# A change to a kernel

A Trainium2 kernel in raw Bass. Each change is traced through the code before it is run; then its result is given, and at the end why.

## The inputs

From the reference program:

~~~python
kernel_name = 'mk_conv_preact_d2_conv_nchw96_d9cb63'
~~~

The reference program's inputs, by name, type and shape:

~~~text
x: float32 [4, 96, 48, 48]
L0_conv_w1: float32 [192, 96]
L0_conv_b1: float32 [192]
L0_conv_w2: float32 [96, 192]
L0_conv_b2: float32 [96]
L0_conv_ln_w: float32 [96]
L0_conv_ln_b: float32 [96]
L1_conv_in_proj_w: float32 [384, 96]
L1_conv_conv_w: float32 [192, 1, 3, 3]
L1_conv_conv_b: float32 [192]
L1_conv_x_proj_w: float32 [4, 38, 192]
L1_conv_dt_proj_w: float32 [4, 192, 6]
L1_conv_dt_proj_b: float32 [4, 192]
L1_conv_A_log: float32 [4, 192, 16]
L1_conv_Ds: float32 [4, 192]
L1_conv_ln_g: float32 [192]
L1_conv_ln_b: float32 [192]
L1_conv_c1_w: float32 [384, 192, 1, 1]
L1_conv_c1_b: float32 [384]
L1_conv_bn1_g: float32 [384]
L1_conv_bn1_b: float32 [384]
L1_conv_bn1_m: float32 [384]
L1_conv_bn1_v: float32 [384]
L1_conv_c2_w: float32 [384, 1, 3, 3]
L1_conv_c2_b: float32 [384]
L1_conv_bn2_g: float32 [384]
L1_conv_bn2_b: float32 [384]
L1_conv_bn2_m: float32 [384]
L1_conv_bn2_v: float32 [384]
L1_conv_c3_w: float32 [96, 384, 1, 1]
L1_conv_c3_b: float32 [96]
L1_conv_se1_w: float32 [48, 96]
L1_conv_se1_b: float32 [48]
L1_conv_se2_w: float32 [96, 48]
L1_conv_se2_b: float32 [96]
~~~

## The kernel

This version passes the check below. Parts that the changes do not touch are left out, as marked.

~~~python
from contextlib import ExitStack
import concourse.bass as bass
from concourse import mybir
BATCH, C, H, W = 4, 96, 48, 48
L = H * W
E = 192
NSTATE = 16
RANK = 6
HALF_WIN = 6
ROWS = 8
CH = ROWS * W
NCH = L // CH
TQ_Y, TQ_X = 8, 16
KEY_Y, KEY_X = TQ_Y + 2 * HALF_WIN, TQ_X + 2 * HALF_WIN
KEYS = KEY_Y * KEY_X
KC = 4 * KEY_X
# ... lines 17 to 19 left out
PADW = W + 2
PADN = PADW * PADW
QS = 6
PC = L // 3
# ... lines 24 to 26 left out
RING = 12
# ... lines 28 to 31 left out
Y_BANK, V_BANK, C_BANK = 0, (2, 4), 6
# ... lines 33 to 37 left out
CUB_SCALE = 3 ** -0.5
LOG_MARGIN = 6e-8
NEG = -1e30
XR = 2 * RANK
def key_origin(i, j):
# ... lines 43 to 49 stand in the diff
        ("lng", 2), ("lnb", 2), ("c1b", 3), ("bn1g", 3), ("bn1b", 3), ("bn1m", 3), ("bn1v", 3),
        ("c2w", 27), ("c2b", 3), ("bn2g", 3), ("bn2b", 3), ("bn2m", 3), ("bn2v", 3),
        ("c3b", 1), ("se1b", 1), ("se2b", 1)]
BACK = [("c1a", 2 * E), ("c1bm", 2 * E), ("c3", 3 * C), ("se1", E // 4), ("se2", E // 2)]
def columns(table):
    at, out = 0, {}
# ... lines 56 to 59 left out
PCOL, PWIDTH = columns(PACK)
BCOL, BWIDTH = columns(BACK)
XPM, XPD = 128, 32 + XR
# ... lines 63 to 65 left out
        self.sem = ctx.enter_context(nc.semaphore(name))
        self.per = per
    def at(self, b, k=None):
        return b * self.per + (self.per if k is None else k)
def build(nc, x, pack, back, xpw, masks, maskq, sels, out):
    f32, bf16 = mybir.dt.float32, mybir.dt.bfloat16
    ALU, ACT, AX = mybir.AluOpType, mybir.ActivationFunctionType, mybir.AxisListType
    with ExitStack() as ctx:
        def sb(name, shape, dt=f32):
            return ctx.enter_context(nc.sbuf_tensor(name, shape, dt))
        def sig(name, per=1):
            return Signal(ctx, nc, name, per)
        PK = sb("packed_weights", [128, PWIDTH])
# ... lines 79 to 81 left out
        MQ = sb("window_query_rows", [24, 128], bf16)
        X1 = sb("x_after_layer0", [C, L])
        XS = [sb(f"scan_input_{g}", [128, L]) for g in range(3)]
        PBC = sb("b_c_split_rows", [96, 4, L], bf16)
        RD = sb("dt_and_c_rows", [128, L])
        U = sb("work", [128, 2 * RING * PC + 8 * PC + L])
        BK = sb("back_weights", [128, BWIDTH])
        SM = sb("small", [128, 128])
        CARRY = SM[:, 0:NSTATE]
        NA = sb("neg_a", [128, QS * NSTATE])
        PS = ctx.enter_context(nc.psum_tensor("psum", [128, 8, 512], f32))
        def w(name, rows=128, lo=0, n=None):
            at, width = PCOL[name]
            return PK[0:rows, at + lo:at + lo + (width - lo if n is None else n)]
        def wb(name, rows=128, lo=0, n=None):
            at, width = BCOL[name]
            return BK[0:rows, at + lo:at + lo + (width - lo if n is None else n)]
        def u(at, width=L, rows=128):
            return U[0:rows, at:at + width]
        def two_banks(bank):
            return PS[:, bank:bank + 2, :].rearrange("p a n -> p (a n)")[:, 0:PC]
# ... lines 103 to 108 left out
        def piece_at(r):
            q, i = divmod(r, 3)
            return (2 - i if q % 2 else i) * PC
        def chunked(ap):
            return ap.rearrange("p (a b) -> p a b", b=CH)
        def image(ap):
            return ap.rearrange("p (h w) -> p h w", w=W)
        def half(h):
            return slice(h * L // 2, (h + 1) * L // 2)
        def ps3(rows, h, lo=0):
            return PS[lo:lo + rows, 3 * h:3 * h + 3, 0:CH]
        def image_t(ap):
            return ap.rearrange("p (w h) -> p h w", h=H)
        def ps6(rows, lo=0):
            return PS[lo:lo + rows, 0:NCH, 0:CH]
        def ps_rows(rows, lo=0):
# ... lines 125 to 128 left out
        def one(name, rows=C, at=0):
            return w(name, rows, at, 1)
        def small(k, rows=C, n=1):
            return SM[0:rows, k:k + n]
        BN_STATS = 0
        MV, VC, DM, MG, STD, RSTD = 36, 38, 39, 40, 42, 44
        T_M8, T_NM, T_E8, T_Z, T_RZ = 46, 62, 64, 80, 116
        S1, B1C, S2, B2C, DSUM = 84, 87, 90, 93, 96
        TSUM, TMEAN, SE1, SE2, LNC = 98, 99, 100, 101, 102
        CT = 104
        EPS5, ONE, CUBB, CUBC, LEAST = 120, 121, 122, 123, 124
        XG, XN, XL, SQ, NR, DD = (k * L for k in range(6))
        HID = [3 * L, 4 * L]
        at = 6 * L
# ... lines 143 to 148 left out
        def tb(name, t, rows=128):
# ... lines 150 to 160 left out
        G = [k * PC for k in range(RING)]
        A = [(RING + k) * PC for k in range(RING)]
        top = 2 * RING * PC
        DL = [top, top + PC]
        CS = [top + 2 * PC, top + 3 * PC]
        UX = [top + 4 * PC, top + 5 * PC]
        TW, TL = top + 6 * PC, top + 7 * PC
        YS = top + 8 * PC
        XP = YS
# ... lines 170 to 180 stand in the diff
        x_in, mask_in, xpw_in, stored = (sig(n) for n in ("x_in", "masks_in", "xpw_in", "stored"))
        gn_stat, gn_mv, gn_mean, gn_mg, gn_dev, gn_vc, gn_var, gn_std, gn_rstd, xg_ready = (
            sig(n, p) for n, p in (("gn_stats", 2 * NCH), ("gn_channel", 2), ("gn_mean", 2), ("gn_mean_sb", 2),
                                   ("gn_dev", 2), ("gn_second", 2), ("gn_var", 2), ("gn_std", 2),
                                   ("gn_rstd", 2), ("gn_out", 2)))
        sq_ready, ssq_ready, nrm_ln, nrm_inv, xn_ready = (sig(n) for n in (
            "squares", "norm2_psum", "norm_ln", "norm_inv", "unit_vectors"))
        mu_ready, dev_ready, dsq_ready, lvar_ready, lvar_ln, linv, lnorm = (sig(n) for n in (
            "ln0_mean", "ln0_dev", "ln0_dev2", "ln0_var", "ln0_var_ln", "ln0_inv", "ln0_scaled"))
        q_ready, k_ready, s_ready, kt_psum, kt_sb, m8_ready, rest_ready, nm_ready, z_ready, exp_ready, exp2_ready, \
            wts_ready, rz_ready, wt_psum, wt_sb, agg_psum, agg_sb, turned_psum, enh_ready = (
                sig(n, TILES) for n in ("queries_copied", "keys_copied", "sims_psum", "keysT_psum", "keysT_sb",
# ... lines 193 to 203 left out
        pbc_in = sig("split_rows_placed", 12 * 16)
        dt_psum, dt_sb, sp_abs, sp_exp, sp_square, sp_ln, sp_quad, sp_cubic, sp_log1p, dlt_ready, cs_ready, \
            ux_ready = (sig(n, p) for n, p in (
# ... lines 207 to 210 left out
        a_ready, g_ready, gu_ready, b_full, v_ready, scanned, y_added = (
            sig(n, PIECES) for n in ("decay", "guard", "guard_dlt_x", "b_in_psum", "scan_term", "scanned", "y_added"))
        carried = sig("state_saved", QS * 2 * NSTATE)
        c_full = sig("c_in_psum", RUNS * len(BY_DVE))
        ch_dve, ch_pool = sig("c_h_vector", RUNS * len(BY_DVE)), sig("c_h_gpsimd", RUNS * len(BY_POOL))
# ... lines 216 to 226 stand in the diff
        ftap, btap = sig("conv_taps", 8), sig("conv2_taps", 16)
        fconv, bconv = sig("conv_sum", 1), sig("conv2_sum", 2)
        tmean, se1_psum, se1_ready, se2_psum, se2_ready, se_plus, out_ready = (sig(n) for n in (
            "t_mean", "se1_psum", "se1_out", "se2_psum", "se2_out", "se_factor", "out_ready"))
        settled = {e.engine: sig(f"settled_{k}") for k, e in
                   enumerate((nc.sync, nc.gpsimd, nc.scalar, nc.vector))}
        setup_v, setup_a = sig("setup_vector"), sig("setup_scalar")
# ... lines 234 to 245 left out
        def saved(b, t):
            q, rest = divmod(t, 3 * NSTATE)
            return carried.sem, carried.at(b, q * 2 * NSTATE + rest + 1)
# ... lines 249 to 252 left out
        def alone(eng, *waits):
            for signal, count in waits:
                eng.wait_ge(signal.sem, count)
            eng.sem_inc(settled[eng.engine].sem, 1)
        block = ctx.enter_context(nc.Block())
        @block.sync
        def _(sp):
            sp.dma_start(PK[:, :], pack).then_inc(loaded.sem, 16)
            sp.dma_start(SEL[:, :], sels).then_inc(loaded.sem, 16)
            sp.dma_start(MQ[:, :], maskq).then_inc(loaded.sem, 16)
            sp.dma_start(BK[:, :], back).then_inc(loaded.sem, 16)
            with sp.Fori(0, BATCH) as b:
                alone(sp, (x_free, x_free.at(b)))
                sp.dma_start(X0, x[bass.ds(b * C, C), :]).then_inc(x_in.sem, 16)
                sp.dma_start(MK, masks).then_inc(mask_in.sem, 16)
                sp.wait_ge(x1_ready.sem, x1_ready.at(b))
                sp.dma_start(u(XP, XPW), xpw).then_inc(xpw_in.sem, 16)
# ... lines 270 to 273 left out
                sp.wait_ge(hi_ready.sem, hi_ready.at(b))
                place(0, HI)
                sp.wait_ge(c_rows_ready.sem, c_rows_ready.at(b))
                sp.dma_start(CD[:, :], RD[64:128, :]).then_inc(c_saved.sem, 16)
                sp.wait_ge(mid_ready.sem, mid_ready.at(b))
                place(1, MID)
                sp.wait_ge(lo_ready.sem, lo_ready.at(b))
                place(2, LO)
                sp.wait_ge(c_saved.sem, c_saved.at(b))
                for t in range(PIECES):
# ... lines 284 to 287 left out
                    at = piece_at(r)
                    turn, k = divmod(by_pool(t), CRING)
                    if turn:
                        sp.wait_ge(ch_pool.sem, ch_pool.at(b, by_pool(t) + 1 - CRING))
                    for lo in (0, 64):
# ... lines 293 to 299 stand in the diff
        def _(pool):
            pool.sem_inc(x_free.sem, 1)
            pool.sem_inc(stored.sem, 16)
            pool.sem_inc(ready.sem, 1)
            with pool.Fori(0, BATCH) as b:
                xn_img, xg_img = image(u(XN, L, C)), image(u(XG, L, C))
                def copies(t):
                    i, j = divmod(t, NT_X)
                    ky, kx = key_origin(i, j)
                    alone(pool, *([(kt_psum, kt_psum.at(b, t - 1))] if t >= 2 else []))
# ... lines 310 to 323 left out
                nc.gpsimd.memset(u(PAD[0], 2 * PADN), 0.0).then_inc(pad_zero.sem, 1)
# ... lines 325 to 346 left out
                def after_scan(t):
                    r, n = divmod(t, NSTATE)
                    if n in BY_POOL:
# ... lines 350 to 352 left out
                        nc.gpsimd.tensor_tensor(ring(A, t), ring(G, t), CR[:, k * PC:(k + 1) * PC], ALU.mult)\
                            .then_inc(ch_pool.sem, 1)
                cubic(0)
                dlt_x(0)
                for t in range(PIECES + LEAD):
                    if t < PIECES:
# ... lines 359 to 365 stand in the diff
                alone(pool, (low_zero, low_zero.at(b, 2)))
                nc.gpsimd.memset(u(PAD2[0], 3 * PADN), 0.0).then_inc(pad2_zero.sem, 1)
        @block.scalar
        def _(act):
            f = nc.scalar.activation
            act.wait_ge(loaded.sem, LOADS)
            act.wait_ge(setup_v.sem, 1)
            f(small(CT, 128, 3), w("bn1v"), ACT.Sqrt, bias=small(EPS5, 128)).then_inc(setup_a.sem, 1)
            f(small(CT + 3, 128, 3), w("bn2v"), ACT.Sqrt, bias=small(EPS5, 128)).then_inc(setup_a.sem, 1)
            f(NA[:, :], w("alog"), ACT.Copy, scale=-1.0).then_inc(setup_a.sem, 1)
            act.wait_ge(ready.sem, CONSTS)
            act.wait_ge(setup_a.sem, 3)
            with act.Fori(0, BATCH) as b:
                def group_norm(l):
                    act.wait_ge(gn_var.sem, gn_var.at(b, l + 1))
                    f(small(STD), PS[0:C, 7, 1:2], ACT.Sqrt, bias=small(EPS5)).then_inc(gn_std.sem, 1)
                def inverse_root(dst, src, bias, ln, done):
                    f(chunked(dst), src, ACT.Ln, bias=bias).then_inc(ln.sem, 1)
                    act.wait_ge(ln.sem, ln.at(b))
                    f(dst, dst, ACT.Exp, scale=-0.5).then_inc(done.sem, 1)
                group_norm(0)
                act.wait_ge(xg_ready.sem, xg_ready.at(b, 1))
                f(u(SQ, L, C), u(XG, L, C), ACT.Square).then_inc(sq_ready.sem, 1)
# ... lines 389 to 391 left out
                f(u(SQ, L, C), u(DD, L, C), ACT.Square).then_inc(dsq_ready.sem, 1)
# ... lines 393 to 395 left out
                for t in range(TILES):
# ... lines 397 to 399 left out
                    f(nm, m8[:, 0:1], ACT.Copy, scale=-1.0).then_inc(nm_ready.sem, 1)
# ... lines 401 to 408 left out
                    f(tb("exp", t).rearrange("p (a n) -> p a n", a=2), PS[:, 2 * p:2 * p + 2, 0:KEYS // 2],
                      ACT.Exp, bias=nm).then_inc(exp_ready.sem, 1)
                    if t >= 2:
                        act.wait_ge(wt_psum.sem, wt_psum.at(b, t - 1))
                    f(tb("wts", t), tb("rest", t), ACT.Exp, bias=nm).then_inc(exp2_ready.sem, 1)
# ... lines 414 to 416 left out
                    f(tb("keysT", t, KC), PS[0:KC, 6, 0:NKC * C], ACT.Copy).then_inc(kt_sb.sem, 1)
# ... lines 418 to 438 left out
                f(image_t(XS[2][64:128, :]), image(U[64:128, ACC:ACC + L]), ACT.Silu,
                  bias=PK[64:128, PCOL["convb"][0] + 1:PCOL["convb"][0] + 2]).then_inc(xs_ready.sem, 1)
# ... lines 441 to 474 left out
                def split_mid(h):
                    act.wait_ge(r1_ready.sem, r1_ready.at(b, h + 1))
                    f(MID[:, half(h)], u(R1 + h * L // 2, L // 2), ACT.Copy).then_inc(mid_ready.sem, 1)
                for h in range(2):
                    act.wait_ge(rd_psum.sem, rd_psum.at(b, h + 1))
                    f(chunked(RD[0:XPD, half(h)]), ps3(XPD, h), ACT.Copy).then_inc(rd_ready.sem, 1)
# ... lines 481 to 492 left out
                for r in range(RUNS):
                    act.wait_ge(dlt_ready.sem, dlt_ready.at(b, r + 1))
                    act.wait_ge(cs_ready.sem, cs_ready.at(b, r + 1))
                    def decay(n):
# ... lines 497 to 500 left out
                        f(ring(A, t), u(DL[r % 2], PC), ACT.Exp, scale=NA[:, k:k + 1]).then_inc(a_ready.sem, 1)
                    def guard(n):
                        t = r * NSTATE + n
                        k = r // 3 * NSTATE + n
                        if t >= RING:
                            act.wait_ge(*product(b, t - RING))
                            if carries(t - RING):
                                old = t - RING
                                m = old % NSTATE
                                last = G[old % RING] + (0 if old // NSTATE // 3 % 2 else PC - 1)
                                act.wait_ge(scanned.sem, scanned.at(b, old + 1))
                                f(CARRY[:, m:m + 1], U[:, last:last + 1], ACT.Copy).then_inc(carried.sem, 1)
# ... lines 513 to 516 left out
                    for block_no in range(NSTATE // BLOCK):
                        parts = (guard, decay) if block_no % 2 == 0 else (decay, guard)
                        for part in parts:
# ... lines 520 to 522 left out
                                part(n)
                            if ahead and block_no == 0 and part == decay:
                                if r >= 1:
                                    raw_dt(r + 1)
                                softplus_abs(r + 1)
                            if ahead and block_no == 1 and part == decay:
# ... lines 529 to 546 stand in the diff
                        act.wait_ge(c1_psum.sem, c1_psum.at(b, 2 * k + h + 1))
                        f(interior(u(PAD2[k], PADN))[:, 3 * h:3 * h + 3], ps_rows(128)[:, 3 * h:3 * h + 3],
                          ACT.Relu, bias=small(B1C + k, 128), scale=small(S1 + k, 128)).then_inc(c1_pad.sem, 1)
                for k in range(2):
                    act.wait_ge(bconv.sem, bconv.at(b, k + 1))
                    f(u(MIX[k]), u(MIX[k]), ACT.Relu, bias=small(B2C + k, 128),
                      scale=small(S2 + k, 128)).then_inc(mix_ready.sem, 1)
                for h in range(2):
                    act.wait_ge(c2_psum.sem, c2_psum.at(b, h + 1))
                    f(chunked(u(MIX[2] + h * L // 2, L // 2)), ps3(128, h), ACT.Relu, bias=small(B2C + 2, 128),
                      scale=small(S2 + 2, 128)).then_inc(mix_ready.sem, 1)
# ... lines 558 to 561 left out
                f(small(TMEAN), small(TSUM), ACT.Copy, scale=1.0 / L).then_inc(tmean.sem, 1)
# ... lines 563 to 566 left out
                f(small(SE2), PS[0:C, 7, 3:4], ACT.Sigmoid, bias=one("se2b")).then_inc(se2_ready.sem, 1)
# ... lines 568 to 570 left out
        def _(pe):
            mm = nc.tensor.matmul
            ident = w("ident")
            pe.wait_ge(loaded.sem, LOADS)
            pe.wait_ge(ready.sem, CONSTS)
            def plane(lhs_rhs, rows, done, lo=0, halves=None):
                for c in range(NCH):
                    if halves is not None and c % 3 == 0:
                        if c == 3:
                            last.then_inc(done.sem, 1)
                        if halves:
                            signal, count = halves[c // 3]
                            pe.wait_ge(signal.sem, count)
                    for k, (lhs, rhs) in enumerate(lhs_rhs):
                        last = mm(PS[lo:lo + rows, c, 0:CH], lhs, rhs(c), start=(k == 0),
                                  stop=(k == len(lhs_rhs) - 1))
                last.then_inc(done.sem, 1)
            def cut(ap):
                return lambda c: ap[:, c * CH:(c + 1) * CH]
            def turned(ap):
                v = ap.rearrange("p (w h) -> p h w", h=H)
                return lambda c: v[:, c * ROWS:(c + 1) * ROWS, :]
# ... lines 593 to 597 left out
            with pe.Fori(0, BATCH) as b:
                def group_norm(l):
                    pe.wait_ge(gn_mv.sem, gn_mv.at(b, l + 1))
                    mm(PS[0:C, 7, 0:1], w("gmean", C), small(MV), start=True, stop=True).then_inc(gn_mean.sem, 1)
                    pe.wait_ge(gn_vc.sem, gn_vc.at(b, l + 1))
                    mm(PS[0:C, 7, 1:2], w("gmean", C), small(VC), start=True, stop=True).then_inc(gn_var.sem, 1)
# ... lines 604 to 613 left out
                def sims(t):
# ... lines 615 to 625 left out
                    for hf in range(2):
                        last = mm(PS[:, 2 * (t % 2) + hf, 0:KEYS // 2], MQ[:, :],
# ... lines 628 to 630 left out
                def aggregate(t):
# ... lines 632 to 635 left out
                    for k in range(NKC):
                        last = mm(PS[:, 7, 0:C], tb("wtsT", t, KC)[:, k * 128:(k + 1) * 128],
                                  tb("keysT", t, KC)[:, k * C:(k + 1) * C], start=(k == 0), stop=(k == NKC - 1))
                    last.then_inc(agg_psum.sem, 1)
                def turn_keys(t):
                    if t >= 1:
                        pe.wait_ge(kt_sb.sem, kt_sb.at(b, t))
                    for k in range(NKC):
                        last = nc.tensor.transpose(PS[0:KC, 6, k * C:(k + 1) * C],
                                                   tb("keys", t, C)[:, k * KC:(k + 1) * KC], w("ident", C, 0, C))
                    last.then_inc(kt_psum.sem, 1)
                def turn_weights(t):
# ... lines 648 to 650 left out
                    for k in range(NKC):
                        last = nc.tensor.transpose(PS[0:KC, 4 + k // 4, (k % 4) * 128:(k % 4) * 128 + 128],
# ... lines 653 to 670 left out
                for k in range(2):
                    plane([(w("w1", C, k * C, C), cut(u(XL, L, C)))], C, hid_psum,
                          halves=[(hid_ready, hid_ready.at(b, h + 1)) for h in range(2)] if k else ())
                plane([(w("w2", C, k * C, C), cut(u(HID[k], L, C))) for k in range(2)], C, ffn_psum,
                      halves=[(hid_ready, hid_ready.at(b, h + 3)) for h in range(2)])
# ... lines 676 to 678 left out
                plane([(w("in_b", C), cut(u(FG, L, C)))], 128, xi_psum,
                      halves=[(xi_pad, xi_pad.at(b, h + 1)) for h in range(2)])
# ... lines 681 to 684 left out
                def dt_product(r):
                    g, s = divmod(r // 3, 2)
                    at = piece_at(r)
                    for c0, cw in PC_CUTS:
                        last = mm(PS[:, C_BANK + c0 // 512, 0:cw],
# ... lines 690 to 700 left out
                for c in range(3):
                    last = dt_rows(c, 1)
                last.then_inc(rd_psum.sem, 1)
                for g in (2, 0, 1):
                    for c in range(3, 6):
                        last = dt_rows(c, g)
# ... lines 707 to 709 left out
                for h in range(2):
                    pe.wait_ge(rd_ready.sem, rd_ready.at(b, h + 1))
                    for c in range(3 * h, 3 * h + 3):
                        for g in range(3):
                            last = mm(PS[0:XPM, c, 0:CH], u(XP + g * XPM, XPM), XS[g][:, c * CH:(c + 1) * CH],
                                      start=(g == 0), stop=(g == 2))
                    last.then_inc(xp_psum.sem, 1)
                pe.wait_ge(dt_sb.sem, dt_sb.at(b, 1))
                dt_product(1)
                def broadcast(r, n, which, bank, done):
# ... lines 720 to 726 left out
                    for c0, cw in PC_CUTS:
                        last = mm(PS[:, bank + c0 // 512, 0:cw], spread,
                                  PBC[:, 2 * which + s, at + c0:at + c0 + cw], start=True, stop=True)
                    last.then_inc(done.sem, 1)
# ... lines 731 to 736 left out
                def add_y(t):
                    r, n = divmod(t, NSTATE)
                    pe.wait_ge(*product(b, t))
                    if n == 0 and r >= 1:
                        pe.wait_ge(y_out.sem, y_out.at(b, r))
                    for c0, cw in PC_CUTS:
                        last = mm(PS[:, Y_BANK + c0 // 512, 0:cw], ident,
                                  ring(A, t)[:, c0:c0 + cw], start=(n == 0), stop=(n == NSTATE - 1),
                                  skip_group_check=True)
                    last.then_inc(y_added.sem, 1)
                for t in range(PIECES):
# ... lines 748 to 760 left out
                    if n in BY_DVE:
                        pe.wait_ge(*product(b, t))
                        after = by_dve(t) + 1
                        r1, k1 = divmod(after, len(BY_DVE))
                        if dt_here and n == DT_AT:
                            dt_product(r + 2)
                        elif r1 < RUNS and not (k1 == 0 and in_c_bank(r1 + 1)):
# ... lines 768 to 793 stand in the diff
                plane([(wb("c3", 128, k * C, C), cut(u(MIX[k]))) for k in range(3)], C, c3_psum,
                      halves=[(mix_ready, mix_ready.at(b, h + 3)) for h in range(2)])
                pe.wait_ge(tmean.sem, tmean.at(b))
                mm(PS[0:E // 4, 7, 2:3], wb("se1", C), small(TMEAN), start=True, stop=True)\
                    .then_inc(se1_psum.sem, 1)
                pe.wait_ge(se1_ready.sem, se1_ready.at(b))
                mm(PS[0:C, 7, 3:4], wb("se2", E // 4), small(SE1, E // 4), start=True, stop=True)\
                    .then_inc(se2_psum.sem, 1)
        @block.vector
        def _(dve):
            v = nc.vector
            v.memset(small(EPS5, 128), 1e-5)
# ... lines 806 to 813 left out
            for k, (cb, g, bb, m, sc, off) in enumerate((("c1b", "bn1g", "bn1b", "bn1m", S1, B1C),
# ... lines 815 to 817 left out
                v.tensor_tensor(dif, w(cb), w(m), ALU.subtract).then_inc(setup_v.sem, 1)
                steps += 2
                dve.wait_ge(setup_v.sem, steps)
                v.tensor_tensor(small(sc, 128, 3), w(g), inv, ALU.mult).then_inc(setup_v.sem, 1)
                steps += 1
                dve.wait_ge(setup_v.sem, steps)
                v.tensor_tensor(dif, dif, small(sc, 128, 3), ALU.mult).then_inc(setup_v.sem, 1)
                steps += 1
                dve.wait_ge(setup_v.sem, steps)
                v.tensor_tensor(small(off, 128, 3), dif, w(bb), ALU.add).then_inc(setup_v.sem, 1)
# ... lines 828 to 832 left out
            with dve.Fori(0, BATCH) as b:
                def group_norm(l, src, dst):
                    stats = small(BN_STATS, C, 6 * NCH).rearrange("p (a k) -> p a k", k=6)
                    for c in range(NCH):
                        v.bn_stats(stats[:, c, :], src[:, c * CH:(c + 1) * CH]).then_inc(gn_stat.sem, 1)
# ... lines 838 to 840 left out
                    v.tensor_copy(small(MG + l), PS[0:C, 7, 0:1]).then_inc(gn_mg.sem, 1)
                    dve.wait_ge(gn_mg.sem, gn_mg.at(b, l + 1))
                    v.tensor_tensor(small(DM), small(MV), small(MG + l), ALU.subtract).then_inc(gn_dev.sem, 1)
# ... lines 844 to 866 left out
                for t in range(TILES + 2):
# ... lines 868 to 895 left out
                    if r >= 0:
# ... lines 897 to 899 left out
                        v.scalar_tensor_tensor(out=dst, in0=dst, scalar=one("ln0b"),
                                               in1=PS[0:C, 7, 128:256].rearrange("p (h w) -> p h w", w=TQ_X),
                                               op0=ALU.add, op1=ALU.add).then_inc(enh_ready.sem, 1)
                dve.wait_ge(enh_ready.sem, enh_ready.at(b))
                v.tensor_tensor(X1[:, :], u(XL, L, C), X0, ALU.add).then_inc(x1_part.sem, 1)
                dve.wait_ge(ffn_psum.sem, ffn_psum.at(b))
                dve.wait_ge(x1_part.sem, x1_part.at(b))
                v.scalar_tensor_tensor(out=chunked(X1[:, :]), in0=ps6(C), scalar=one("b2"), in1=chunked(X1[:, :]),
                                       op0=ALU.add, op1=ALU.add).then_inc(x1_ready.sem, 1)
                dve.wait_ge(x1_ready.sem, x1_ready.at(b))
                def diagonals(at, weights, done):
                    v.tensor_tensor(u(at, 9 * 128).rearrange("p (k m) -> p k m", k=9),
                                    w("ident").unsqueeze(1).broadcast_to([128, 9, 128]),
                                    weights.unsqueeze(2).broadcast_to([128, 9, 128]), ALU.mult)\
                        .then_inc(done.sem, 1)
                def depthwise(acc, pad, weights, lo, tap, done):
                    pv = pad.rearrange("p (h w) -> p h w", w=PADW)
                    for k in range(9):
                        src, wk = pv[:, k // 3:k // 3 + H, k % 3:k % 3 + W], weights[:, k:k + 1]
                        if k == 0:
                            v.tensor_scalar(image(acc), src, wk, None, ALU.mult).then_inc(tap.sem, 1)
                        else:
                            dve.wait_ge(tap.sem, tap.at(b, lo + k))
                            v.scalar_tensor_tensor(out=image(acc), in0=src, scalar=wk, in1=image(acc),
                                                   op0=ALU.mult, op1=ALU.add)\
                                .then_inc(tap.sem if k < 8 else done.sem, 1)
# ... lines 926 to 929 left out
                for h in range(2):
                    dve.wait_ge(hi_ready.sem, hi_ready.at(b, h + 1))
                    v.tensor_tensor(chunked(u(R1 + h * L // 2, L // 2)), ps3(128, h), chunked(HI[:, half(h)]),
                                    ALU.subtract).then_inc(r1_ready.sem, 1)
# ... lines 934 to 936 left out
                def log1p(r):
                    dve.wait_ge(sp_cubic.sem, sp_cubic.at(b, r + 1))
                    dve.wait_ge(sp_ln.sem, sp_ln.at(b, r + 1))
                    v.scalar_tensor_tensor(out=log_at(r), in0=log_at(r), scalar=LOG_MARGIN, in1=u(TW, PC),
                                           op0=ALU.add, op1=ALU.min).then_inc(sp_log1p.sem, 1)
                def dlt(r):
                    dve.wait_ge(sp_log1p.sem, sp_log1p.at(b, r + 1))
                    v.scalar_tensor_tensor(out=u(DL[r % 2], PC), in0=u(DL[r % 2], PC), scalar=0.0, in1=log_at(r),
                                           op0=ALU.max, op1=ALU.add).then_inc(dlt_ready.sem, 1)
                def cumsum(r):
                    q, i = divmod(r, 3)
                    dve.wait_ge(dlt_ready.sem, dlt_ready.at(b, r + 1))
                    d, least, o = u(DL[r % 2], PC), log_at(r), u(CS[r % 2], PC)
                    if q % 2:
                        d, least, o = d[:, ::-1], least[:, ::-1], o[:, ::-1]
# ... lines 952 to 966 stand in the diff
                def times_b(t):
                    vk = two_banks(V_BANK[t % 2])
                    dve.wait_ge(gu_ready.sem, gu_ready.at(b, t + 1))
                    dve.wait_ge(b_full.sem, b_full.at(b, t + 1))
                    v.tensor_tensor(vk, ring(G, t), vk, ALU.mult).then_inc(v_ready.sem, 1)
                times_b(0)
                for r in range(RUNS):
                    q, i = divmod(r, 3)
                    for n in range(NSTATE):
                        t = r * NSTATE + n
                        gk, ak, vk = ring(G, t), ring(A, t), two_banks(V_BANK[t % 2])
# ... lines 978 to 988 left out
                        if n in BY_DVE:
                            dve.wait_ge(scanned.sem, scanned.at(b, t + 1))
                            dve.wait_ge(c_full.sem, c_full.at(b, by_dve(t) + 1))
                            v.tensor_tensor(ak, gk, two_banks(C_BANK), ALU.mult).then_inc(ch_dve.sem, 1)
                        if r + 1 < RUNS and n == slot(r, FIRST_LOG1P_AT, LOG1P_AT):
                            log1p(r + 1)
                        if r + 1 < RUNS and n == slot(r, FIRST_DLT_AT, DLT_AT):
# ... lines 996 to 1021 stand in the diff
                dve.wait_ge(se2_ready.sem, se2_ready.at(b))
                v.tensor_scalar(small(SE2), small(SE2), 1.0, None, ALU.add).then_inc(se_plus.sem, 1)
                dve.wait_ge(se_plus.sem, se_plus.at(b))
                v.scalar_tensor_tensor(out=u(OUT, L, C), in0=u(T3, L, C), scalar=small(SE2), in1=X1[:, :],
                                       op0=ALU.mult, op1=ALU.add).then_inc(out_ready.sem, 1)
                dve.wait_ge(out_ready.sem, out_ready.at(b))
def kernel(**inputs):
    import numpy as np
# ... lines 1030 to 1036 left out
    pk = np.zeros((128, PWIDTH), np.float32)
    def put(table, arr, name, value, lo=0, row=0):
        value = value.reshape(value.shape[0], -1)
        at, width = table[name]
        assert lo + value.shape[1] <= width
        arr[row:row + value.shape[0], at + lo:at + lo + value.shape[1]] = value
    def P(name, value, lo=0, row=0):
        put(PCOL, pk, name, value, lo, row)
    P("ident", np.eye(128, dtype=np.float32))
    same = (np.arange(C)[:, None] // 3 == np.arange(C)[None, :] // 3)
    P("gmean", np.where(same, np.float32(1 / 3), np.float32(0)))
# ... lines 1048 to 1053 stand in the diff
    ip = l1["in_proj_w"]
    P("in_a", ip[0:128].T)
    P("in_b", ip[128:192].T)
    P("in_b", ip[128:192].T, 64)
    P("z_a", ip[E:E + 128].T)
    P("z_b", ip[E + 128:2 * E].T)
    for s in range(2):
        for i, k in enumerate((s, 2 + s)):
            wt = l1["dt_proj_w"][k].T
            row = 32 * s + RANK * i
            P("dtw", wt[:, 0:128], i * 128, row)
            P("dtw", wt[:, 128:192], 256 + 64 * i, row)
# ... lines 1066 to 1084 left out
    for name, src in (("lng", "ln_g"), ("lnb", "ln_b")):
        P(name, l1[src][0:128, None])
        P(name, l1[src][128:192, None], 1)
    for name, src in (("c1b", "c1_b"), ("bn1g", "bn1_g"), ("bn1b", "bn1_b"), ("bn1m", "bn1_m"), ("bn1v", "bn1_v"),
                      ("c2b", "c2_b"), ("bn2g", "bn2_g"), ("bn2b", "bn2_b"), ("bn2m", "bn2_m"), ("bn2v", "bn2_v")):
# ... lines 1090 to 1103 left out
    for s in range(2):
        for i, k in enumerate((s, 2 + s)):
            wt = l1["x_proj_w"][k].T
            parts = [(xp, 64 * bc + 32 * s + NSTATE * i, wt[:, RANK + NSTATE * bc:RANK + NSTATE * (bc + 1)])
# ... lines 1108 to 1112 left out
    eye = np.eye(2 * NSTATE, dtype=np.float32)
# ... lines 1114 to 1143 left out
~~~

## The check

Each version is built for the chip and then run in the instruction-level simulator with its race detector on. The run must end, and the outputs must be finite and agree with the reference within bounds. A version can fail by a data race, a semaphore race, a deadlock, NaN or inf, wrong values, a read of memory that it has not written, or a refusal by the build. The simulator fills memory that was never written with NaN and refuses most reads of bytes that still belong to an earlier tile.

## Change 1, to the kernel above

~~~diff
--- before.py
+++ after.py
@@ -43,7 +43,7 @@
     return (min(max(TQ_Y * i - HALF_WIN, 0), H - KEY_Y), min(max(TQ_X * j - HALF_WIN, 0), W - KEY_X))
 def kind(i, n):
     return 0 if i == 0 else (2 if i == n - 1 else 1)
-PACK = [("ident", 128), ("gmean", C), ("mean96", C), ("sum96", C), ("mean192", 128),
+PACK = [("ident", 128), ("gmean", C), ("mean96", C), ("sum96", C), ("mean192", 128), ("dev_a", 128), ("dev_b", 64), ("minus_mean", 128),
         ("w1", 2 * C), ("w2", 2 * C), ("in_a", 128), ("in_b", 128), ("z_a", 128), ("z_b", 64),
         ("dtw", 3 * 128), ("b1", 2), ("b2", 1), ("ln0w", 1), ("ln0b", 1),
         ("convw", 18), ("convb", 2), ("dtb", QS), ("alog", QS * NSTATE), ("ds", 8),
@@ -170,11 +170,11 @@
         assert T2 + L // 2 <= top
         YA, YB, SA, SBQ, SD = (k * L for k in range(5))
         PAD2 = [5 * L + k * PADN for k in range(3)]
-        ZG = PAD2[2] + PADN
-        BDIAG = ZG + L
+        BDIAG = PAD2[2] + PADN
         assert BDIAG + 9 * 128 <= YS + L
         MIX = [4 * L, 3 * L, 2 * L]
         T3, OUT = 0, L
+        ZG, ZA = XS[1], XS[2]
         loaded = sig("weights_loaded")
         ready = sig("constants_ready")
         x_free = sig("x_plane_free")
@@ -216,11 +216,13 @@
         c_saved = sig("c_rows_in_dram", 16)
         c_ring = [sig(f"c_ring_{k}", 32 * RUNS * len(BY_POOL) // CRING) for k in range(CRING)]
         y_out = sig("y_run_out", RUNS)
-        ys_psum, ys_sb, ymu_psum, yd_ready, ysq_ready, yvar_psum, yvar_ln, yinv, yunit = (
-            sig(n, p) for n, p in (("ys_psum", 2), ("ys", 2), ("y_mean", 1), ("y_dev", 2), ("y_dev2", 2),
-                                   ("y_var", 1), ("y_var_ln", 1), ("y_inv", 1), ("y_unit", 2)))
+        dev_psum, yd_ready, ysq_ready, yvar_psum, yvar_ln, yinv, yunit = (sig(n, p) for n, p in (
+            ("y_dev_psum", 4), ("y_dev", 4), ("y_dev2", 4), ("y_var", 2), ("y_var_ln", 2), ("y_inv", 2),
+            ("y_unit", 4)))
+        y_low = sig("y_run_low_rows", 3)
+        za_sb = sig("z_copied", 2)
         zg_ready, z_psum, u_ready, pad2_zero, bdiag, c1_psum, c1_pad, c2_psum, mix_ready, c3_psum, t3_ready = (
-            sig(n, p) for n, p in (("z_input", 1), ("z_psum", 2), ("gated", 2), ("pads2_zero", 1),
+            sig(n, p) for n, p in (("z_input", 1), ("z_psum", 4), ("gated", 4), ("pads2_zero", 1),
                                    ("conv2_diag", 1), ("c1_psum", 6), ("c1_padded", 6), ("c2_psum", 2),
                                    ("c2_out", 4), ("c3_psum", 2), ("c3_out", 1)))
         low_zero = sig("second_group_rows_zero", 2)
@@ -293,7 +295,7 @@
                         row = 32 * s + n + (NSTATE if g == 1 or (g == 2 and lo) else 0)
                         sp.dma_start(CR[lo:lo + 64, k * PC:(k + 1) * PC],
                                      CD[row:row + 1, at:at + PC].broadcast_to([64, PC])).then_inc(c_ring[k].sem, 16)
-                sp.wait_ge(ys_psum.sem, ys_psum.at(b))
+                sp.wait_ge(dev_psum.sem, dev_psum.at(b))
                 sp.sem_inc(x_free.sem, 1)
             sp.wait_ge(stored.sem, 16 * (BATCH + 1))
         @block.gpsimd
@@ -359,7 +361,7 @@
                         guard_dlt_x(t)
                     if t >= LEAD:
                         after_scan(t - LEAD)
-                alone(pool, (ys_psum, ys_psum.at(b, 1)), (carried, carried.at(b)))
+                alone(pool, (y_out, y_out.at(b)), (carried, carried.at(b)))
                 nc.gpsimd.memset(U[64:128, YB:YB + L], 0.0).then_inc(low_zero.sem, 1)
                 alone(pool, (low_zero, low_zero.at(b, 1)))
                 nc.gpsimd.memset(U[64:128, SBQ:SBQ + L], 0.0).then_inc(low_zero.sem, 1)
@@ -529,18 +531,19 @@
                                 softplus_exp(r + 1)
                                 softplus_square(r + 1)
                                 softplus_ln(r + 1)
-                act.wait_ge(y_out.sem, y_out.at(b))
-                act.wait_ge(carried.sem, carried.at(b))
-                act.wait_ge(ys_psum.sem, ys_psum.at(b, 1))
-                f(chunked(u(YA)), ps6(128), ACT.Identity, bias=small(DSUM, 128)).then_inc(ys_sb.sem, 1)
-                act.wait_ge(ys_psum.sem, ys_psum.at(b, 2))
-                f(chunked(u(YB, L, 64)), ps6(64), ACT.Identity, bias=small(DSUM + 1, 64)).then_inc(ys_sb.sem, 1)
-                act.wait_ge(yd_ready.sem, yd_ready.at(b, 1))
-                f(u(SA), u(YA), ACT.Square).then_inc(ysq_ready.sem, 1)
-                act.wait_ge(yd_ready.sem, yd_ready.at(b, 2))
-                f(u(SBQ, L, 64), u(YB, L, 64), ACT.Square).then_inc(ysq_ready.sem, 1)
-                act.wait_ge(yvar_psum.sem, yvar_psum.at(b))
-                inverse_root(u(SD), ps6(128), small(EPS5, 128), yvar_ln, yinv)
+                for h in range(2):
+                    act.wait_ge(z_psum.sem, z_psum.at(b, h + 1))
+                    f(chunked(ZA[:, half(h)]), PS[:, 2 + 3 * h:5 + 3 * h, 0:CH], ACT.Copy).then_inc(za_sb.sem, 1)
+                for k, (src, at, rows) in enumerate(((YA, SA, 128), (YB, SBQ, 64))):
+                    for h in range(2):
+                        act.wait_ge(yd_ready.sem, yd_ready.at(b, 2 * k + h + 1))
+                        f(u(at, L, rows)[:, half(h)], u(src, L, rows)[:, half(h)], ACT.Square).then_inc(ysq_ready.sem, 1)
+                for h in range(2):
+                    act.wait_ge(yvar_psum.sem, yvar_psum.at(b, h + 1))
+                    f(chunked(u(SD)[:, half(h)]), ps3(128, h), ACT.Ln, bias=small(EPS5, 128)).then_inc(yvar_ln.sem, 1)
+                for h in range(2):
+                    act.wait_ge(yvar_ln.sem, yvar_ln.at(b, h + 1))
+                    f(u(SD)[:, half(h)], u(SD)[:, half(h)], ACT.Exp, scale=-0.5).then_inc(yinv.sem, 1)
                 act.wait_ge(pad2_zero.sem, pad2_zero.at(b))
                 for k in range(3):
                     for h in range(2):
@@ -768,26 +771,35 @@
                             broadcast(r1, BY_DVE[k1], 1, C_BANK, c_full)
                 for t in range(PIECES - LAG, PIECES):
                     add_y(t)
+                def half_plane(lhs_rhs, rows, bank, h, done):
+                    for c in range(3 * h, 3 * h + 3):
+                        for k, (lhs, rhs) in enumerate(lhs_rhs):
+                            last = mm(PS[0:rows, bank + c % 3, 0:CH], lhs, rhs(c), start=(k == 0),
+                                      stop=(k == len(lhs_rhs) - 1))
+                    last.then_inc(done.sem, 1)
+                pe.wait_ge(zg_ready.sem, zg_ready.at(b))
+                for h in range(2):
+                    half_plane([(w("z_a", C), cut(ZG[0:C, :]))], 128, 2 + 3 * h, h, z_psum)
                 pe.wait_ge(y_out.sem, y_out.at(b))
-                plane([(ident, cut(XS[0][:, :])), (ident, turned(XS[1][:, :]))], 128, ys_psum)
-                pe.wait_ge(ys_sb.sem, ys_sb.at(b, 1))
-                plane([(ident[:, 0:64], cut(XS[2][:, :])), (ident[:, 64:128], turned(XS[2][:, :]))], 64, ys_psum)
-                pe.wait_ge(ys_sb.sem, ys_sb.at(b, 2))
+                pe.wait_ge(y_low.sem, y_low.at(b))
+                for h in range(2):
+                    pe.wait_ge(za_sb.sem, za_sb.at(b, h + 1))
+                    half_plane([(w("dev_a"), cut(XS[0])), (w("minus_mean"), cut(RD))], 128, 3 * h, h, dev_psum)
+                for h in range(2):
+                    pe.wait_ge(yd_ready.sem, yd_ready.at(b, h + 1))
+                    half_plane([(w("dev_b"), cut(RD)), (w("minus_mean")[:, 0:64], cut(XS[0]))], 64, 3 * h, h, dev_psum)
                 pe.wait_ge(low_zero.sem, low_zero.at(b))
-                plane([(w("mean192"), cut(u(YA))), (w("mean192"), cut(u(YB)))], 128, ymu_psum)
-                pe.wait_ge(yd_ready.sem, yd_ready.at(b))
-                pe.wait_ge(ysq_ready.sem, ysq_ready.at(b))
-                plane([(w("mean192"), cut(u(SA))), (w("mean192"), cut(u(SBQ)))], 128, yvar_psum)
-                pe.wait_ge(yvar_ln.sem, yvar_ln.at(b))
-                pe.wait_ge(zg_ready.sem, zg_ready.at(b))
-                plane([(w("z_a", C), cut(u(ZG, L, C)))], 128, z_psum)
-                pe.wait_ge(u_ready.sem, u_ready.at(b, 1))
-                plane([(w("z_b", C), cut(u(ZG, L, C)))], 64, z_psum)
-                pe.wait_ge(u_ready.sem, u_ready.at(b, 2))
+                for h in range(2):
+                    pe.wait_ge(ysq_ready.sem, ysq_ready.at(b, h + 3))
+                    half_plane([(w("mean192"), cut(u(SA))), (w("mean192"), cut(u(SBQ)))], 128, 3 * h, h, yvar_psum)
+                for h in range(2):
+                    pe.wait_ge(yvar_ln.sem, yvar_ln.at(b, h + 1))
+                    half_plane([(w("z_b", C), cut(ZG[0:C, :]))], 64, 3 * h, h, z_psum)
                 for k in range(3):
                     plane([(wb("c1a", 128, k * 128, 128), cut(u(YA))),
                            (wb("c1bm", 128, k * 128, 128), cut(u(YB)))], 128, c1_psum,
-                          halves=[(c1_pad, c1_pad.at(b, 2 * k + h - 1)) for h in range(2)] if k else ())
+                          halves=[(c1_pad, c1_pad.at(b, 2 * k + h - 1)) if k else (u_ready, u_ready.at(b, 2 * h + 2))
+                                  for h in range(2)])
                 pe.wait_ge(c1_pad.sem, c1_pad.at(b))
                 pe.wait_ge(bdiag.sem, bdiag.at(b))
                 plane(taps(u(PAD2[2], PADN), u(BDIAG, 9 * 128)), 128, c2_psum, halves=())
@@ -952,15 +964,34 @@
                     last = CS[(r + 1) % 2] + (0 if q % 2 else PC - 1)
                     v.tensor_tensor_scan(o, d, least, U[:, last:last + 1] if i else 0.0, ALU.add, ALU.max)\
                         .then_inc(cs_ready.sem, 1)
+                def turned_piece(ap, at):
+                    return ap.rearrange("p (h w) -> p w h", w=W)[:, at // H:(at + PC) // H, :]
+                def by_column(ap):
+                    return ap.rearrange("p (w h) -> p w h", h=H)
                 def y_run(r):
-                    at = piece_at(r)
+                    at, g, bank = piece_at(r), r // 6, two_banks(Y_BANK)
                     dve.wait_ge(y_added.sem, y_added.at(b, (r + 1) * NSTATE))
                     if r // 3 % 2 == 0:
-                        v.tensor_copy(u(YS + at, PC), two_banks(Y_BANK)).then_inc(y_out.sem, 1)
+                        if g == 1:
+                            dve.wait_ge(y_out.sem, y_out.at(b, 6))
+                            v.tensor_tensor(by_column(u(YS + at, PC)), turned_piece(XS[0], at), by_column(bank),
+                                            ALU.add).then_inc(y_out.sem, 1)
+                        else:
+                            v.tensor_copy(u(YS + at, PC), bank).then_inc(y_out.sem, 1)
                     else:
                         dve.wait_ge(y_out.sem, y_out.at(b, 3 * (r // 3)))
-                        v.tensor_tensor(XS[r // 6][:, at:at + PC], u(YS + at, PC), two_banks(Y_BANK), ALU.add)\
-                            .then_inc(y_out.sem, 1)
+                        if g == 0:
+                            v.scalar_tensor_tensor(out=XS[0][:, at:at + PC], in0=u(YS + at, PC), scalar=small(DSUM, 128),
+                                                   in1=bank, op0=ALU.add, op1=ALU.add).then_inc(y_out.sem, 1)
+                        elif g == 1:
+                            v.tensor_tensor(turned_piece(XS[0], at), by_column(u(YS + at, PC)), by_column(bank),
+                                            ALU.add).then_inc(y_out.sem, 1)
+                        else:
+                            v.scalar_tensor_tensor(out=RD[0:64, at:at + PC], in0=u(YS + at, PC, 64),
+                                                   scalar=small(DSUM + 1, 64), in1=bank[0:64], op0=ALU.add,
+                                                   op1=ALU.add).then_inc(y_low.sem, 1)
+                            v.tensor_tensor(turned_piece(RD[64:128, :], at), by_column(U[64:128, YS + at:YS + at + PC]),
+                                            by_column(bank[64:128]), ALU.add).then_inc(y_out.sem, 1)
                 log1p(0)
                 dlt(0)
                 cumsum(0)
@@ -996,26 +1027,33 @@
                             dlt(r + 1)
                         if r + 1 < RUNS and n == slot(r, FIRST_CUMSUM_AT, CUMSUM_AT):
                             cumsum(r + 1)
+                v.tensor_scalar(ZG[0:C, :], X1[:, :], small(MG + 1), small(RSTD + 1), ALU.subtract, ALU.mult)\
+                    .then_inc(zg_ready.sem, 1)
                 y_run(RUNS - 1)
-                dve.wait_ge(ys_psum.sem, ys_psum.at(b, 1))
-                v.tensor_scalar(u(ZG, L, C), X1[:, :], small(MG + 1), small(RSTD + 1), ALU.subtract, ALU.mult)\
-                    .then_inc(zg_ready.sem, 1)
+                parts = ((YA, 128), (YB, 64))
+                for k, (at, rows) in enumerate(parts):
+                    for h in range(2):
+                        dve.wait_ge(dev_psum.sem, dev_psum.at(b, 2 * k + h + 1))
+                        v.tensor_copy(chunked(u(at, L, rows)[:, half(h)]), ps3(rows, h)).then_inc(yd_ready.sem, 1)
                 diagonals(BDIAG, w("c2w", 128, 18, 9), bdiag)
-                dve.wait_ge(ymu_psum.sem, ymu_psum.at(b))
-                v.tensor_tensor(chunked(u(YA)), chunked(u(YA)), ps6(128), ALU.subtract).then_inc(yd_ready.sem, 1)
-                v.tensor_tensor(chunked(u(YB, L, 64)), chunked(u(YB, L, 64)), ps6(64), ALU.subtract)\
-                    .then_inc(yd_ready.sem, 1)
-                dve.wait_ge(yinv.sem, yinv.at(b))
-                parts = ((YA, 128, 0), (YB, 64, 1))
-                for at, rows, k in parts:
-                    v.scalar_tensor_tensor(out=u(at, L, rows), in0=u(at, L, rows), scalar=one("lng", rows, k),
-                                           in1=u(SD, L, rows), op0=ALU.mult, op1=ALU.mult).then_inc(yunit.sem, 1)
-                for at, rows, k in parts:
-                    dve.wait_ge(yunit.sem, yunit.at(b, k + 1))
-                    dve.wait_ge(z_psum.sem, z_psum.at(b, k + 1))
-                    v.scalar_tensor_tensor(out=chunked(u(at, L, rows)), in0=chunked(u(at, L, rows)),
-                                           scalar=one("lnb", rows, k), in1=ps6(rows), op0=ALU.add, op1=ALU.mult)\
-                        .then_inc(u_ready.sem, 1)
+                for h in range(2):
+                    dve.wait_ge(yinv.sem, yinv.at(b, h + 1))
+                    for k, (at, rows) in enumerate(parts):
+                        y = u(at, L, rows)[:, half(h)]
+                        dve.wait_ge(yd_ready.sem, yd_ready.at(b, 2 * k + h + 1))
+                        v.scalar_tensor_tensor(out=y, in0=y, scalar=one("lng", rows, k), in1=u(SD, L, rows)[:, half(h)],
+                                               op0=ALU.mult, op1=ALU.mult).then_inc(yunit.sem, 1)
+                    for k, (at, rows) in enumerate(parts):
+                        y = chunked(u(at, L, rows)[:, half(h)])
+                        dve.wait_ge(yunit.sem, yunit.at(b, 2 * h + k + 1))
+                        if k == 0:
+                            dve.wait_ge(za_sb.sem, za_sb.at(b, h + 1))
+                            z = chunked(ZA[:, half(h)])
+                        else:
+                            dve.wait_ge(z_psum.sem, z_psum.at(b, 3 + h))
+                            z = ps3(64, h)
+                        v.scalar_tensor_tensor(out=y, in0=y, scalar=one("lnb", rows, k), in1=z, op0=ALU.add,
+                                               op1=ALU.mult).then_inc(u_ready.sem, 1)
                 for k in range(2):
                     dve.wait_ge(c1_pad.sem, c1_pad.at(b, 2 * k + 2))
                     depthwise(u(MIX[k]), u(PAD2[k], PADN), w("c2w", 128, 9 * k, 9), 8 * k, btap, bconv)
@@ -1048,6 +1086,10 @@
     P("mean96", np.full((C, C), 1 / 96, np.float32))
     P("sum96", np.ones((C, C), np.float32))
     P("mean192", np.full((128, 128), 1 / 192, np.float32))
+    eye64 = np.eye(64, dtype=np.float32)
+    P("dev_a", np.eye(128, dtype=np.float32) - np.float32(1 / 192))
+    P("dev_b", np.concatenate([eye64, eye64]) - np.float32(1 / 192))
+    P("minus_mean", np.full((128, 128), -1 / 192, np.float32))
     P("w1", l0["w1"].T)
     P("w2", l0["w2"][:, 0:C].T)
     P("w2", l0["w2"][:, C:2 * C].T, C)
~~~

### Trace

1. The diff, in order.
 - PACK gains `dev_a` 128, `dev_b` 64, `minus_mean` 128.
 - ZG leaves U for XS[1]; new `ZA = XS[2]`; BDIAG moves down to PAD2[2]+PADN.
 - Signals: the ys_*/mean ones go; `dev_psum`, `y_low`, `za_sb` come; z_psum, u_ready, yd, ysq become 4, yvar_psum, yvar_ln, yinv 2.
 - SP frees the x plane on dev_psum. Pool's memset waits y_out in place of ys_psum, beside carried.
 - ACT: za copies, half squares, half Ln and Exp.
 - PE: half planes in banks 2-7, then 3h to 3h+2.
 - DVE: y_run sums into XS[0] and RD; zg precedes y_run(17); the tail works by halves.
 - Host: three matrices.

2. Space. 320 columns add 1280 bytes per partition. The total cannot be formed: SEL, CR and lines 79-81 are not printed. The new names get widths 128, 64, 128, and the `P(...)` arrays have exactly those widths.

3. U layout, PC=768, L=2304. G is 0..9216, A 9216..18432, top 18432. PAD2 starts at 11520, 14020, 16520 and ends at 19020. BDIAG is 19020..20172, below YS at 24576. YA=0, YB=2304, SA=4608, SBQ=6912, SD=9216. BDIAG touches DL[1] and CS[0], whose readers feed products that precede y_out, and the diagonals follow dev_psum. Clear.

4. y_run layout. r=0..2 copies to YS. r=3 (at=1536) waits y_out 3 and writes XS[0] with DSUM. Can it overwrite x that Pool still needs? Runs 4 and 5 take pieces 768 and 0, so no. r=6 waits y_out 6; `turned_piece(XS[0], 0)` is [p, w 0..16, h 48], and `by_column` of YS and of the bank is [p,16,48]. Shapes and meaning agree. r=9 waits y_out 9 before writing back to XS[0] in row order. DSUM enters once.

5. r=12..14 copies all 128 rows to YS. r=15 (at=1536) adds rows 0:64 into RD[0:64] with DSUM+1, and rows 64:128 turned into RD[64:128]. Is RD still live? RD[64:128] went to CD under c_saved, which SP awaits before filling the C ring. dt rows lie in 0:44; dt_product(17) reads piece 0, which only y_run(17) writes. Its operand line is unprinted, but it is issued in run 15, before the y_added 256 that y_run(15) awaits. After r=17, pieces 1536, 768, 0 cover RD[0:64] and w 32..47, 16..31, 0..15 cover RD[64:128]. Every byte that PE reads is written.

6. Bank Y reuse: PE's run 16 waits `y_out.at(b, 16)`, incremented by the second DVE instruction of r=15; the first, reading bank[0:64], signals y_low. Does the later increment cover it? The Trainium skill (PSUM page) calls the VectorE queue strict FIFO, and its Vector page says the next op does not start until the pipe empties. This is a read ahead of a foreign write, not a same-engine read-after-write. It holds. PE finally waits on both signals, so the RD data is covered too.

7. z_a. DVE issues zg after its last loop instruction, writing XS[1][0:96]; XS[1]'s scan input ended with run 11. PE has issued all add_y before waiting zg_ready. Half 0 writes banks 2-4, half 1 banks 5-7; V banks 2-5 and C banks 6-7 had their last DVE reads before zg. y_run(17) reads banks 0-1 only. ACT reads 2-4, then 5-7, each after its z_psum count, and writes XS[2], whose last scan reader fed a gu_ready that DVE has passed. No bank is shared.

8. dev_psum. Half 0 waits y_out, y_low, za_sb 1, writes 0-2. Half 1 waits za_sb 2, writes 3-5; bank 5 belonged to the second za copy, finished. The second pair waits yd_ready 1 and 2, after DVE copied those banks. yvar half h waits ysq h+3, and that square waited yd 3+h, so banks are free and both squares exist. z_b waits yvar_ln h+1. c1 waits u_ready 2 then 4: increments run (h0: 2), (h1: 4), matching the z_b reads of banks 0-2 and 3-5. All counts reach per.

9. Arithmetic: dev_a gives x[m] minus XS[0]'s part of the mean and minus_mean over RD the rest. dev_b gives RD[m]+RD[m+64] minus the RD mean part, and minus_mean over XS[0] completes it. Variance, lng, lnb and the product with z keep their old form; z rows 0:128 come from ZA, the low 64 from PSUM. Values agree.

10. ACT lost its carried wait. Could the state save still be reading G? The last saves are for t=271, taken before guard 283 on ACT; scan 283 follows that guard, then product, y_added and y_out. Pool waits y_out; DVE writes YA after dev_psum, which PE starts after y_out. The read is ordered. Zeroed rows 64:128 of YB and SBQ are awaited through low_zero before yvar and c1.

11. Operands. DVE takes at most one PSUM input in each new instruction; slices at partition 64 match; ACT's PSUM reads are fp32. Squares read YA before DVE scales it, since yinv follows yvar, which follows ysq. In-place Exp waits yvar_ln.

12. Next batch. SP frees the x plane after `dev_psum.at(b)`, all four. XS[0] and RD have no reader after that. XS[1] is still read by z_b, and XS[2] as ZA by DVE. Would X0 or MK land there? They are written as ready-made views, so they may alias an XS plane, and the lines defining them are left out. Nothing printed places them in XS[1] or XS[2]. This remains the open exposure.

13. Weighing: semaphore counts, banks, layouts and liveness close. The riskiest printed access is dev_psum into banks 2-5 after z_a, closed by `pe.wait_ge(za_sb.sem, za_sb.at(b, h + 1))`. The unseen X0/MK placement, a race if it overlaps XS[1] or XS[2], and the space sum keep doubt alive. A pass is forecast.

Verdict before the run: it passes the check (chance of passing: 73 in 100).

### Result

The version passed the check. It also gave the right result on a Trainium2 chip.

## Why change 1 passed

A near version failed with a data race:

~~~text
PsumBankConflict: PSUM bank conflict (core 0): Activation READ(psum) and the earlier DVE READ(psum) both use PSUM bank 0, partitions 0-31, and nothing orders them: the earlier instruction is DVE instruction #929 and engine Activation is only synchronized with DVE instructions through #928.
Prior Instruction I-15443 : DVE TensorCopy wait:S[y_dev_psum]>=R[DVE_tmp_15440] out=[dt.float32@work_set:[[26880, 128], [1, 1152]]] in=[dt.float32@psum_set:[[4096, 128], [512, 3], [1, 384]]]  update:S[y_dev]++1
[cut]
~~~

From that version to this one:

~~~diff
--- before.py
+++ after.py
@@ -535,8 +535,8 @@
                     act.wait_ge(z_psum.sem, z_psum.at(b, h + 1))
                     f(chunked(ZA[:, half(h)]), PS[:, 2 + 3 * h:5 + 3 * h, 0:CH], ACT.Copy).then_inc(za_sb.sem, 1)
-                for k, (at, rows) in enumerate(((SA, 128), (SBQ, 64))):
+                for k, (src, at, rows) in enumerate(((YA, SA, 128), (YB, SBQ, 64))):
                     for h in range(2):
-                        act.wait_ge(dev_psum.sem, dev_psum.at(b, 2 * k + h + 1))
-                        f(chunked(u(at, L, rows)[:, half(h)]), ps3(rows, h), ACT.Square).then_inc(ysq_ready.sem, 1)
+                        act.wait_ge(yd_ready.sem, yd_ready.at(b, 2 * k + h + 1))
+                        f(u(at, L, rows)[:, half(h)], u(src, L, rows)[:, half(h)], ACT.Square).then_inc(ysq_ready.sem, 1)
                 for h in range(2):
                     act.wait_ge(yvar_psum.sem, yvar_psum.at(b, h + 1))
@@ -788,9 +788,7 @@
                 for h in range(2):
                     pe.wait_ge(yd_ready.sem, yd_ready.at(b, h + 1))
-                    pe.wait_ge(ysq_ready.sem, ysq_ready.at(b, h + 1))
                     half_plane([(w("dev_b"), cut(RD)), (w("minus_mean")[:, 0:64], cut(XS[0]))], 64, 3 * h, h, dev_psum)
                 pe.wait_ge(low_zero.sem, low_zero.at(b))
                 for h in range(2):
-                    pe.wait_ge(yd_ready.sem, yd_ready.at(b, h + 3))
                     pe.wait_ge(ysq_ready.sem, ysq_ready.at(b, h + 3))
                     half_plane([(w("mean192"), cut(u(SA))), (w("mean192"), cut(u(SBQ)))], 128, 3 * h, h, yvar_psum)
~~~

The change could most easily have broken where `dev_psum` is evacuated. DVE copies banks 0-2 and then 3-5 into YA, and ACT must produce the squares of the same values. In this version ACT waits `yd_ready.at(b, 2 * k + h + 1)` and squares `u(src, L, rows)[:, half(h)]`, which is SBUF data that DVE has finished writing. The squares therefore do not touch those banks.

The near version made ACT wait on `dev_psum` and square `ps3(rows, h)`. The same PE increment released both readers, and nothing ordered them. The message names DVE instruction #929, a TensorCopy of [512, 3] by [1, 384] from PSUM, with no offset printed, into the work buffer. That is the first YA half, in banks 0-2. The Activation read of bank 0 is likely the first half Square.

The deciding rule comes from the message and from the Trainium skill's PSUM page: two engines may not use one bank and quadrant together, reads against reads included.

The chain also frees the banks. The third and fourth squares wait for `yd_ready` 3 and 4, so PE's `ysq_ready.at(b, h + 3)` implies that the YB copies have left the banks. The separate `yd_ready` wait before the variance product could therefore go.

The trace in hindsight. The forecast was right. Step 8 decided most of it, with "that square waited yd 3+h, so banks are free". Step 8 traced the `yd_ready` chain, but as bank reuse by PE, and step 11 traced the order of the squares, but as YA being rewritten. Neither asked whether ACT and DVE could read one bank together, and step 13 named the `za_sb` wait instead.

Step 3 is incomplete: "BDIAG touches DL[1] and CS[0]" omits DL[0], 18432..19200, which 19020..20172 also overlaps; the same ordering covers it. Step 6 cites the pipe-empty rule without its exception for an op that is not held.

Step 12 rested on left-out lines for X0 and MK, and step 2 left the space sum open. The build, the simulator pass and the chip's right result leave no sign of a fault in either.

To carry over. When a change splits the evacuation of a PSUM plane between ACT and DVE, check whether one PE increment releases both onto the same bank. Two reads of one bank and quadrant conflict too, unless the engines are ordered, as when one engine waits for the other, or one of them reads the SBUF copy.
